# A change to a kernel

A Trainium2 kernel in raw Bass. Each change is traced through the code before it is run; then its result is given, and at the end why.

## The inputs

From the reference program:

~~~python
kernel_name = 'mk_conv_seq_d1_conv_nchw256_4bc06a'
_drawn_inputs = setup_inputs
def setup_inputs(seed: int = 0):
    np.random.seed(seed)
    _w = jnp.asarray
    def _rec_inputs():
        import jax
        import jax.numpy as jnp
        _gk = jax.random.key(seed)
        x = 7.22e-05 + 1 * jax.random.normal(jax.random.fold_in(_gk, 1), (32, 256, 32, 32), jnp.float32)
        return x
    x = _rec_inputs()
    def _L0_conv_setup():
        import jax, jax.numpy as jnp
        import numpy as np
        T_FRAME = 8
        BN_EPS = 1e-05
        def _conv1x1(x_flat, w, b):
            return jnp.einsum('oc,ncp->nop', w, x_flat) + b[None, :, None]
        key = jax.random.key(seed)
        ks = jax.random.split(key, 9)
        N, C, H, W = (32, 256, 32, 32)
        scale = 1.0 / np.sqrt(C)
        return {'x': jax.random.normal(ks[0], (N, C, H, W), dtype=jnp.float32), 'w1': jax.random.normal(ks[1], (C, C), dtype=jnp.float32) * scale, 'b1': jax.random.normal(ks[2], (C,), dtype=jnp.float32) * 0.01, 'w2': jax.random.normal(ks[3], (C, C), dtype=jnp.float32) * scale, 'b2': jax.random.normal(ks[4], (C,), dtype=jnp.float32) * 0.01, 'w0': jax.random.normal(ks[5], (C, C), dtype=jnp.float32) * scale, 'b0': jax.random.normal(ks[6], (C,), dtype=jnp.float32) * 0.01, 'gamma': jax.random.normal(ks[7], (C,), dtype=jnp.float32) * 0.1 + 1.0, 'beta': jax.random.normal(ks[8], (C,), dtype=jnp.float32) * 0.01}
    _L0_conv_all = _L0_conv_setup()
    _L0_conv_in = {k: v for k, v in _L0_conv_all.items() if k in ('w1', 'b1', 'w2', 'b2', 'w0', 'b0', 'gamma', 'beta', )}
    del _L0_conv_all
    return {
        "x": x,
        "L0_conv_w1": _L0_conv_in["w1"],
        "L0_conv_b1": _L0_conv_in["b1"],
        "L0_conv_w2": _L0_conv_in["w2"],
        "L0_conv_b2": _L0_conv_in["b2"],
        "L0_conv_w0": _L0_conv_in["w0"],
        "L0_conv_b0": _L0_conv_in["b0"],
        "L0_conv_gamma": _L0_conv_in["gamma"],
        "L0_conv_beta": _L0_conv_in["beta"],
    }
def setup_inputs(seed=0):
    import zlib
    import numpy as np
    out = dict(_drawn_inputs(seed))
    spreads = {}
    factors = {'L0_conv_b1': 8.0, 'L0_conv_b2': 8.0, 'L0_conv_b0': 8.0, 'L0_conv_beta': 8.0}
    for name, (base, spread) in spreads.items():
        noise = np.random.default_rng([zlib.crc32(name.encode()), seed]).standard_normal(out[name].shape)
        drawn = base * np.exp(spread * noise) if base else spread * noise
        out[name] = jnp.asarray(drawn.astype(out[name].dtype))
    for name, factor in factors.items():
        out[name] = (out[name] * factor).astype(out[name].dtype)
    return out
~~~

## The kernel

This version passes the check below. Parts that the changes do not touch are left out, as marked.

~~~python
from contextlib import ExitStack
import numpy as np
import concourse.bass as bass
from concourse import mybir
from concourse.alu_op_type import AluOpType as ALU
ACT = mybir.ActivationFunctionType
F32 = mybir.dt.float32
F32R = mybir.dt.float32r
AX_X = mybir.AxisListType.X
P = 128
T = 8
SBUF_START = 16640
EPS = 1e-5
STEPS = T - 1
STRIPS = 8
SLOTS = STEPS * STRIPS
BLOCK = 32
CARRY = 4
LAG = 8
HEAD = 12
XRING = 3
LAST = 2
STAGES = 2
N_STRIP = SLOTS
N_PAIR = SLOTS // 4
N_Z = 2 * STEPS
N_VAL = 4 * T
N_SPLIT = 2 * T
N_OUT = 4 * T
CARRIED = 16 * 16
def nth(v, per_video, index):
    return v * per_video + (index + 1)
def values_of_slot(k, last=False):
    step, strip = divmod(k, STRIPS)
    if k == SLOTS - 1:
        return [] if last else [4 * T + j for j in range(4)]
    if step < 2:
        return [4 * (step + 1) + j for j in range(4)] if strip == STRIPS - 1 else []
    return [4 * (step + 1) + 2 * (strip - 4) + j for j in range(2)] if strip in (4, 5) else []
def nth_by_two(v, per_video, index):
    assert per_video % 2 == 0 and index % 2 == 1
    return (v * (per_video // 2) + (index + 1) // 2) * 2
def units_of_slot(k):
    units = [("scores", k)]
    step, strip = divmod(k, STRIPS)
    if strip == STRIPS - 1:
        units += [("z", 2 * (step + 1) + m) for m in range(2)]
    units += [("values", index) for index in values_of_slot(k)]
    return units
BUFFERS = 3
UNITS = [u for k in range(SLOTS) for u in units_of_slot(k)]
assert len(UNITS) % BUFFERS == 0
BUFFER = {u: n % BUFFERS for n, u in enumerate(UNITS)}
def before_in_buffer(unit):
    n = UNITS.index(unit) - BUFFERS
    kind, index = UNITS[n]
    return (kind, index) if n >= 0 else (kind, index - {"scores": N_STRIP, "z": N_Z, "values": N_VAL}[kind])
def out_quarter(k):
    step, eighth = divmod(k - LAG, STRIPS)
    return step, eighth // 4, eighth % 4 // 2, eighth % 2 == 1
def out_tiles(k):
    step, half, m, _ = out_quarter(k)
    if step == 0:
        return [(f, 4 * half + 2 * m + f) for f in range(2)]
    if step > 0:
        return [(step + 1, 4 * (step + 1) + 2 * half + m)]
    frame = step + 1 + STEPS
    return [(frame, 4 * frame + 2 * half + m - N_OUT)]
def conv_attention_norm(nc, x, w1, b1, w2, b2, w0, b0, gamma, beta, out):
    N, C, H, W = x.shape
    HW = H * W
    VIDEOS = N // T
    assert C == 2 * P and HW == STRIPS * P and N % T == 0
    SCALE = float(C) ** -0.5
    CW = C + 2
    HALF = HW // 2
    x_d = x.rearrange("n (c p) h w -> n p c (h w)", p=P)
    out_d = out.rearrange("n (c p) h w -> n p c (h w)", p=P)
    attended_d = nc.dram_tensor("attended", (N, P, 2, HW), F32, kind="Internal").ap()
    with ExitStack() as ctx:
        def sem(name):
            return ctx.enter_context(nc.semaphore(name))
        places = {}
        top = [SBUF_START]
        def sb(name, shape, dt, at=None):
            size = int(np.prod(shape[1:])) * 4
            places[name] = top[0] if at is None else at
            if at is None:
                top[0] += -(-size // 32) * 32
            return nc.alloc_sbuf_tensor_at(name, shape, dt, offset=places[name])
        def psum(name, shape):
            return ctx.enter_context(nc.psum_tensor(name, shape, F32))
        stats = sb("stats", [P, 2, 2 * N, 6], F32)
# ... lines 94 to 106 left out
        scores_done = sem("scores_done")
# ... lines 108 to 112 left out
        flipped = sem("flipped")
        carried = [sem(f"carried{i}") for i in range(2)]
# ... lines 115 to 119 left out
        z_done = sem("z_done")
        z_hi = sem("z_hi")
        z_split = sem("z_split")
        values_done = sem("values_done")
# ... lines 124 to 126 left out
        out_copied = sem("out_copied")
        stats_done = sem("stats_done")
        out_stored = [sem(f"out_stored{i}") for i in range(STAGES)]
# ... lines 130 to 133 left out
        Q = sb("Q", [P, 2, P // BLOCK, 2, STRIPS, BLOCK], F32)
        turned = sb("turned", [P, 2 * P // BLOCK, STRIPS, BLOCK], F32)
        probs = sb("probs", [P, HW], F32)
        stage = sb("stage", [P, STAGES, HALF], F32)
# ... lines 138 to 152 left out
        xh, xl = xs[:, :, 0], xs[:, :, 1]
        zh, zl = zs[:, 0], zs[:, 1]
        vh, vl = vs[:, :, 0], vs[:, :, 1]
        ph, pl = ps[:, :, 0], ps[:, :, 1]
        sp = [psum(f"sp{i}", [P, 2, HALF]) for i in range(BUFFERS)]
        op = [psum(f"op{i}", [P, HALF]) for i in range(2)]
        FRAME = 2 * HW * 4
        homes = [("xs", 0), ("xs", 2), ("vs", 0), ("xs", 4), ("zs", 0), ("Q", 0), ("ps", 0), ("ps", 2)]
        RING = len(homes)
        ROUNDS = N // RING
        assert N % RING == 0
        pairs = [sb(f"pair{i}", [P, 2, 2, HW], F32, at=places[name] + k * FRAME) for i, (name, k) in enumerate(homes)]
        moments = sb("moments", [P, 2, 2], F32)
        varied = sb("varied", [P, 2], F32)
        root = sb("root", [P, 2], F32)
        guess = sb("guess", [P, 2], F32)
        error = sb("error", [P, 2], F32)
        gain = sb("gain", [P, 2], F32)
        offset = sb("offset", [P, 2], F32)
        chain = sem("chain")
        var_ready = sem("var_ready")
        root_ready = sem("root_ready")
        affine_ready = sem("affine_ready")
        pair_loaded = [sem(f"pair_loaded{i}") for i in range(RING)]
        pair_scaled = sem("pair_scaled")
        pair_summed = sem("pair_summed")
        pair_stored = [sem(f"pair_stored{i}") for i in range(RING)]
        w1_s, w2_s, w0_s = [sb(name, [P, 2, C], F32, at=places["Q"] + n * 2 * C * 4)
                            for n, name in enumerate(("w1_s", "w2_s", "w0_s"))]
        def strip_blocks(parts, k):
            first = k % 2 + 8 * (k // 2 % 2)
            return parts[:, first:first - k % 2 + 8:2]
        def strip_of(parts, k):
            blocks = parts.shape[1]
            first = k % 2 + (8 * (k // 2 % 2) if blocks == HALF // BLOCK else 0)
            return parts[:, first:first - k % 2 + 8:2].rearrange("p i j s -> p i (j s)")
        def last_strip(k):
            unit = ("z", 2 * STEPS + k % 2)
            return sp[BUFFER[unit]][:].rearrange("p a (j q) -> p (a j) q", q=P)
        def arrival(k):
            return turned[:] if k // 2 % 2 == 0 else strips_landing[:, (k // 4) % 2]
        landing = sb("landing", [P, XRING, 2, 2, HW], F32, at=places["xs"])[:, :, 1]
        strips_landing = sb("strips_landing", list(ps.shape), F32, at=places["ps"])[:, :, 1]
        def span(a, b):
            return slice(a * P, b * P)
        with nc.Block() as block:
            @block.gpsimd
            def _(pool):
                nc.gpsimd.memset(ident[:], 0.0).then_inc(ident_zero, 1)
                pool.wait_ge(ident_zero, 1)
                nc.gpsimd.affine_select(out=ident[:], in_=ident[:], compare_op=ALU.not_equal, fill=1.0,
                                        base=0, pattern=[[-1, P]], channel_multiplier=1).then_inc(ident_ready, 1)
                def turned_lo_of(v, k):
                    half = (k // 4) % 2
                    pool.wait_ge(turned_hi, nth(v, N_STRIP, k))
                    nc.gpsimd.tensor_tensor(strip_of(pl[:, half], k), strip_of(arrival(k), k),
                                            strip_of(ph[:, half].bitcast(F32), k), ALU.subtract
                                            ).then_inc(turned_split, 1)
                for k in range(CARRY, HEAD):
                    turned_lo_of(0, k - CARRY)
                with pool.Fori(0, VIDEOS - 1) as v:
                    for k in range(HEAD, SLOTS):
                        turned_lo_of(v, k - CARRY)
                    for k in range(HEAD):
                        turned_lo_of(v + 1, k - CARRY)
                for k in range(HEAD, SLOTS + CARRY - LAST):
                    turned_lo_of(VIDEOS - 1, k - CARRY)
            @block.sync
            def _(sp_):
                for dst, src in ((w1_s, w1), (w2_s, w2)):
                    sp_.dma_start(dst[:], src.rearrange("(t p) c -> p t c", p=P)).then_inc(products_loaded, 16)
                sp_.dma_start(w0_s[:], w0.rearrange("(t p) c -> p t c", p=P)).then_inc(weights_loaded, 16)
                with nc.allow_non_contiguous_dma(reason="columns of 256 numbers"):
                    for dst, src in ((b1_c, b1), (b2_c, b2)):
                        sp_.dma_start(dst[:], src.rearrange("(t p) -> p t", p=P)).then_inc(weights_loaded, 16)
                    sp_.dma_start(landing[:, 0], x_d[0]).then_inc(x_loaded, 16)
                    for dst, src in ((b0_c, b0), (gamma_c, gamma), (beta_c, beta)):
                        sp_.dma_start(dst[:], src.rearrange("(t p) -> p t", p=P)).then_inc(columns_loaded, 16)
                def load_x(v, frame):
                    sp_.dma_start(landing[:, frame % T % XRING], x_d[v * T + frame]).then_inc(x_loaded, 16)
                def carry(v, k):
                    sp_.wait_ge(flipped, nth(v, N_STRIP, k))
                    if k // 2 % 2 == 0 and not (isinstance(v, int) and nth(v, N_STRIP, k - 4) <= 0):
                        sp_.wait_ge(turned_split, nth_by_two(v, N_STRIP, k - 4))
                    to = arrival(k)
                    base = to.shape[1] - 2 * P // BLOCK if k // 2 % 2 else 0
                    for i in range(P // BLOCK):
                        for j in range(P // BLOCK):
                            sp_.dma_start(
                                to[BLOCK * j:BLOCK * (j + 1), base + 2 * i:base + 2 * i + 2],
                                Q[BLOCK * i:BLOCK * (i + 1), k // 2 % 2, j]).then_inc(carried[k // 2 % 2], 16)
                def load_pair(n, i):
                    sp_.dma_start(pairs[i][:, 0], attended_d[n]).then_inc(pair_loaded[i], 16)
                    sp_.dma_start(pairs[i][:, 1], x_d[n]).then_inc(pair_loaded[i], 16)
                def slot(v, k, first=False, last=False, tail=False):
                    step, strip = divmod(k, STRIPS)
                    if not tail:
                        if k % 4 == 1:
                            carry(v, k)
                    _, half, m, second = out_quarter(k)
                    if second and not (first and k < LAG):
                        for frame, tile in out_tiles(k):
                            n = v * T + (frame if tile >= 0 else frame - T)
                            sp_.wait_ge(out_copied, nth(v, N_OUT, tile))
                            sp_.dma_start(attended_d[n][:, m, half * HALF:(half + 1) * HALF],
                                          stage[:, tile % STAGES, :]).then_inc(out_stored[tile % STAGES], 16)
                    if k == SLOTS - 5 and not last and not tail:
                        sp_.wait_ge(x_hi, nth(v, N_SPLIT, 2 * 7))
                        load_x(v, T)
                    if strip == STRIPS - 1 and not (last and step == STEPS - 1) and not tail:
                        sp_.wait_ge(z_done, nth(v, N_Z, 2 * (step + 1) + 1))
                        load_x(v, step + 2 if step < STEPS - 1 else T + 1)
                    if k % 4 == 3 and not tail and not (last and k >= SLOTS - LAST):
                        carry(v, k)
                sp_.wait_ge(x_hi, 1)
                load_x(0, 1)
                for k in range(HEAD):
                    slot(0, k, first=True)
                with sp_.Fori(0, VIDEOS - 1) as v:
                    for k in range(HEAD, SLOTS):
                        slot(v, k)
                    for k in range(HEAD):
                        slot(v + 1, k)
                end = VIDEOS - 1
                left = {
                    STRIPS * 6: [(0, [(z_done, nth(end, N_Z, 2 * 6 + 1))])],
                    SLOTS - 2: [(1, [(values_done, nth(end, N_VAL, 4 * 7 + 3))])],
                    SLOTS: [(2, [(out_done, nth(end, N_OUT, 4 * 6 + 3))]),
                            (3, [(scores_done, VIDEOS * N_STRIP)]), (4, [])],
                    SLOTS + 1: [(5, [(carried[0], VIDEOS * N_PAIR * CARRIED),
                                     (carried[1], (VIDEOS * N_PAIR - 1) * CARRIED)])],
                    SLOTS + 4: [(6, [(out_done, nth(end, N_OUT, 4 * 7 + 1))]), (7, [])],
                }
                for k in range(HEAD, SLOTS + LAG):
                    if k < SLOTS:
                        slot(end, k, last=True)
                    else:
                        slot(VIDEOS, k - SLOTS, tail=True)
                    if k == STRIPS * 6:
                        for s in out_stored:
                            sp_.wait_ge(s, 16 * end * N_OUT // STAGES)
                    for i, waits in left.get(k, []):
                        for done, count in waits:
                            sp_.wait_ge(done, count)
                        load_pair(i, i)
                for s in out_stored:
                    sp_.wait_ge(s, 16 * VIDEOS * N_OUT // STAGES)
                with sp_.Fori(1, ROUNDS) as g:
                    for i in range(RING):
                        sp_.wait_ge(pair_stored[i], 16 * g)
                        load_pair(g * RING + i, i)
            @block.tensor
            def _(pe):
                def product(outs, weights, movings, start=True, stop=True):
                    n = len(weights)
                    for c, (w_hi, w_lo) in enumerate(weights):
                        for w, part in ((w_hi, 0), (w_hi, 1), (w_lo, 0)):
                            for h, o in enumerate(outs):
                                mm = nc.tensor.matmul(o, w, movings[c][h][part],
                                                      start=start and c == 0 and part == 0 and w is w_hi,
                                                      stop=stop and c == n - 1 and w is w_lo)
                    return mm
# ... lines 315 to 333 left out
                def wait_buffer(v, unit):
                    kind, index = before_in_buffer(unit)
                    if kind == "scores":
                        if not (isinstance(v, int) and nth(v, N_STRIP, index) <= 0):
                            pe.wait_ge(exp_done, nth(v, N_STRIP, index))
                    elif kind == "z":
                        pe.wait_ge(z_split, nth(v, N_Z, index))
                    else:
                        pe.wait_ge(values_split, nth(v, N_VAL, index))
                def scores(v, k):
                    step, strip = divmod(k, STRIPS)
                    key = max(step - 1, 0) % XRING
                    wait_buffer(v, ("scores", k))
                    if strip == 0:
                        pe.wait_ge(z_split, nth(v, N_Z, 2 * step + 1))
                    a = span(strip, strip + 1)
                    halves = [slice(h * HALF, (h + 1) * HALF) for h in range(2)]
                    product([sp[BUFFER["scores", k]][:, h, :] for h in range(2)],
                            [(zh[:, c, a], zl[:, c, a]) for c in range(2)],
                            [[(xh[:, key, c, s], xl[:, key, c, s]) for s in halves] for c in range(2)]
                            ).then_inc(scores_done, 1)
                def make_z(v, frame):
                    for m in range(2):
                        index = 2 * frame + m
                        q = frame % STEPS % XRING
                        wait_buffer(v, ("z", index))
                        pe.wait_ge(x_split, nth(v, N_SPLIT, 2 * (frame if frame < STEPS else T) + 1))
                        halves = [slice(h * HALF, (h + 1) * HALF) for h in range(2)]
                        product([sp[BUFFER["z", index]][:, h, :] for h in range(2)],
                                [(mh[:, c, span(m, m + 1)], ml[:, c, span(m, m + 1)]) for c in range(2)],
                                [[(xh[:, q, c, s], xl[:, q, c, s]) for s in halves] for c in range(2)]
                                ).then_inc(z_done, 1)
                def make_values(v, indices):
                    for index in indices:
                        frame, j = divmod(index, 4)
                        q = frame % T % XRING
                        wait_buffer(v, ("values", index))
                        pe.wait_ge(x_split, nth(v, N_SPLIT, 2 * frame + 1))
                        for i in range(2):
                            a = span(2 * j + i, 2 * j + i + 1)
                            mm = product([sp[BUFFER["values", index]][:, i, 0:CW]],
                                         [(xh[:, q, c, a], xl[:, q, c, a]) for c in range(2)],
                                         [[(wvh[:, c, :], wvl[:, c, :])] for c in range(2)])
                        mm.then_inc(values_done, 1)
                def turn_last(k):
                    pe.wait_ge(probs_done, VIDEOS * N_STRIP - SLOTS + k + 1)
                    wait_buffer(VIDEOS - 1, ("z", 2 * STEPS + k % 2))
                    for j in range(STRIPS):
                        tr = nc.tensor.transpose(last_strip(k)[:, j, :], probs[:, span(j, j + 1)], ident[:])
                    tr.then_inc(last_turned, 1)
                def attend(v, k, last=False):
                    step, half, m, second = out_quarter(k)
                    for frame, tile in out_tiles(k):
                        if not second:
                            if m == 0:
                                if last and k == LAG - 4:
                                    pe.wait_ge(turned_split, VIDEOS * N_STRIP - LAST)
                                    pe.wait_ge(last_split, LAST)
                                else:
                                    pe.wait_ge(turned_split, nth(v, N_STRIP, STRIPS * step + 4 * half + 3))
                                pe.wait_ge(values_split, nth(v, N_VAL, 4 * (step + 1) + 3 if step >= 0 else -1))
                            if not (isinstance(v, int) and nth(v, N_OUT, tile - 2) <= 0):
                                pe.wait_ge(out_copied, nth(v, N_OUT, tile - 2))
                        gs = range(4 * second, 4 * second + 4)
                        mm = product([op[tile % 2][:].rearrange("p (n s) -> p n s", s=BLOCK)],
# ... lines 399 to 402 left out
                        if second:
                            mm.then_inc(out_done, 1)
                def slot(v, k, first=False, last=False):
                    step, strip = divmod(k, STRIPS)
                    scores(v, k)
                    if strip == STRIPS - 1 and not (last and step == STEPS - 1):
                        make_z(v, step + 1)
                    if last and k == SLOTS - 1:
                        turn_last(k - 1)
                    if not (first and k < LAG):
                        attend(v, k)
                    make_values(v, values_of_slot(k, last))
# ... lines 415 to 431 left out
            def _(act):
                def split_x(v, frame, c):
                    q = frame % T % XRING
                    act.wait_ge(x_loaded, 16 * nth(v, T, frame))
                    nc.scalar.activation(xh[:, q, c, :], landing[:, q, c, :], ACT.Copy).then_inc(x_hi, 1)
                def values_hi_of(v, indices):
                    for index in indices:
                        frame, j = divmod(index, 4)
                        act.wait_ge(values_done, nth(v, N_VAL, index))
                        nc.scalar.activation(vh[:, frame % 2, 2 * j:2 * j + 2, :],
                                             sp[BUFFER["values", index]][:, :, 0:C],
                                             ACT.Copy).then_inc(values_hi, 1)
                def z_hi_of(v, index):
                    for m in range(2):
                        act.wait_ge(z_done, nth(v, N_Z, index + m))
                        nc.scalar.activation(zh[:, m, :], sp[BUFFER["z", index + m]][:].rearrange("p a b -> p (a b)"),
                                             ACT.Identity, bias=u_c[:, m:m + 1]).then_inc(z_hi, 1)
                def turned_hi_of(v, k):
                    act.wait_ge(carried[k // 2 % 2], CARRIED * nth(v, N_PAIR, k // 4))
                    if k % 4 == 0 and not (isinstance(v, int) and v == 0 and k + CARRY - 1 < LAG):
                        act.wait_ge(out_done, nth(v, N_OUT, out_tiles(k + CARRY - 1)[-1][1]))
                    nc.scalar.activation(strip_of(ph[:, (k // 4) % 2], k), strip_of(arrival(k), k), ACT.Copy
                                         ).then_inc(turned_hi, 1)
                def copy_out(v, k):
                    _, _, m, second = out_quarter(k)
                    if second:
                        for _, tile in out_tiles(k):
                            act.wait_ge(out_done, nth(v, N_OUT, tile))
                            if not (isinstance(v, int) and nth(v, N_OUT, tile - STAGES) <= 0):
                                act.wait_ge(out_stored[tile % STAGES],
                                            16 * (v * (N_OUT // STAGES) + (tile - tile % STAGES) // STAGES))
                                act.wait_ge(stats_done, nth(v, N_OUT, tile - STAGES))
                            for r in range(2):
                                copy = nc.scalar.activation(
                                    stage[:, tile % STAGES, span(2 * r, 2 * r + 2)].rearrange(
                                        "p (k i s) -> p i k s", k=2, s=BLOCK),
                                    op[tile % 2][:, span(2 * r, 2 * r + 2)].rearrange(
                                        "p (i k s) -> p i k s", k=2, s=BLOCK),
                                    ACT.Identity, bias=b0_c[:, m:m + 1])
                            copy.then_inc(out_copied, 1)
                def slot(v, k, first=False, last=False):
                    step, strip = divmod(k, STRIPS)
                    if strip in (1, 2):
                        split_x(v, step + 1, strip - 1)
                    if k in (SLOTS - 3, SLOTS - 2) and not last:
                        split_x(v, T, k - (SLOTS - 3))
                    act.wait_ge(shift_done, nth(v, N_STRIP, k))
                    if last and k == SLOTS - 1:
                        act.wait_ge(last_turned, 1)
                    elif not (first and k < 1):
                        act.wait_ge(flipped, nth(v, N_STRIP, k - 1))
                    nc.scalar.activation(probs[:], sp[BUFFER["scores", k]][:].rearrange("p a b -> p (a b)"),
                                         ACT.Exp, bias=shift[:, k % 2:k % 2 + 1],
                                         accum_out=total[:, k % 2:k % 2 + 1]).then_inc(exp_done, 1)
                    if strip == STRIPS - 1 and not (last and step == STEPS - 1):
                        z_hi_of(v, 2 * (step + 1))
                    if k % 4 == 2 and not (first and k < CARRY):
                        turned_hi_of(v, k - CARRY)
                        turned_hi_of(v, k - CARRY + 1)
                    if not (first and k < LAG):
                        copy_out(v, k)
                    values_hi_of(v, values_of_slot(k, last))
                    if k % 4 == 0 and not (first and k < CARRY):
                        turned_hi_of(v, k - CARRY)
                        turned_hi_of(v, k - CARRY + 1)
                for c in range(2):
                    split_x(0, 0, c)
                act.wait_ge(prep_mm, 1)
                nc.scalar.activation(mh[:], sp[0][:, :, 0:C], ACT.Copy, scale=SCALE).then_inc(prep_hi, 1)
                nc.scalar.activation(wvh[:, :, 0:C], sp[1][:, :, 0:C], ACT.Copy).then_inc(prep_hi, 1)
                z_hi_of(-1, 2 * STEPS)
                values_hi_of(-1, values_of_slot(SLOTS - 1))
                act.wait_ge(columns_loaded, 16 * 3)
                for k in range(HEAD):
                    slot(0, k, first=True)
# ... lines 507 to 513 left out
                for k in range(LAG):
                    if k == 0:
                        turned_hi_of(VIDEOS, -4)
                        turned_hi_of(VIDEOS, -3)
                        for n in range(LAST):
                            act.wait_ge(last_turned, n + 1)
                            nc.scalar.activation(strip_blocks(ph[:, 1], SLOTS - LAST + n),
                                                 last_strip(n).rearrange("p j (i s) -> p i j s", s=BLOCK), ACT.Copy
                                                 ).then_inc(last_hi, 1)
                    copy_out(VIDEOS, k)
                act.wait_ge(var_ready, 1)
                nc.scalar.activation(root[:], varied[:], ACT.Sqrt).then_inc(root_ready, 1)
                act.wait_ge(affine_ready, 1)
                def scale(n, i, g):
                    act.wait_ge(pair_loaded[i], 32 * (g + 1))
                    for c in range(2):
                        nc.scalar.activation(pairs[i][:, 0, c, :], pairs[i][:, 0, c, :], ACT.Identity,
                                             bias=offset[:, c:c + 1], scale=gain[:, c:c + 1]).then_inc(pair_scaled, 1)
                def store(n, i):
                    act.wait_ge(pair_summed, 2 * (n + 1))
                    act.dma_start(out_d[n], pairs[i][:, 0]).then_inc(pair_stored[i], 16)
                scale(0, 0, 0)
                for i in range(1, RING):
                    scale(i, i, 0)
                    store(i - 1, i - 1)
                with act.Fori(1, ROUNDS) as g:
                    for i in range(RING):
                        store(g * RING + i - 1, (i - 1) % RING)
                        scale(g * RING + i, i, g)
                store(N - 1, RING - 1)
                for i in range(RING):
                    act.wait_ge(pair_stored[i], 16 * ROUNDS)
            @block.vector
            def _(dve):
                nc.vector.memset(wvh[:, :, CW - 1:CW].bitcast(F32), 0.0)
                nc.vector.memset(wvl[:, :, CW - 1:CW].bitcast(F32), 0.0)
                def split_x(v, frame, c):
                    q = frame % T % XRING
                    dve.wait_ge(x_hi, nth(v, N_SPLIT, 2 * frame + c))
                    nc.vector.tensor_tensor(xl[:, q, c, :], landing[:, q, c, :], xh[:, q, c, :].bitcast(F32),
                                            ALU.subtract).then_inc(x_split, 1)
                def values_lo_of(v, indices):
                    for index in indices:
                        frame, j = divmod(index, 4)
                        values = sp[BUFFER["values", index]]
                        dve.wait_ge(values_hi, nth(v, N_VAL, index))
                        nc.vector.tensor_scalar(r_all[:, frame % T, 2 * j:2 * j + 2], values[:, :, C], r_bias[:], None,
                                                ALU.add)
                        nc.vector.tensor_tensor(vl[:, frame % 2, 2 * j:2 * j + 2, :], values[:, :, 0:C],
                                                vh[:, frame % 2, 2 * j:2 * j + 2, :].bitcast(F32),
                                                ALU.subtract).then_inc(values_split, 1)
                def z_lo_of(v, index):
                    for m in range(2):
                        dve.wait_ge(z_hi, nth(v, N_Z, index + m))
                        nc.vector.scalar_tensor_tensor(
                            out=zl[:, m, :], in0=sp[BUFFER["z", index + m]][:].rearrange("p a b -> p (a b)"),
                            scalar=u_c[:, m:m + 1], in1=zh[:, m, :].bitcast(F32), op0=ALU.add,
                            op1=ALU.subtract).then_inc(z_split, 1)
                def statistics(v, k):
                    _, half, m, second = out_quarter(k)
                    if second:
                        for frame, tile in out_tiles(k):
                            n = (v * T + (frame if tile >= 0 else frame - T)) * 2 + half
                            dve.wait_ge(out_copied, nth(v, N_OUT, tile))
                            nc.vector.bn_stats(stats[:, m, n, :], stage[:, tile % STAGES, :]).then_inc(stats_done, 1)
                def slot(v, k, first=False, last=False):
                    step, strip = divmod(k, STRIPS)
                    two = slice(k % 2, k % 2 + 1)
                    r = r_all[:, step, strip:strip + 1]
                    dve.wait_ge(scores_done, nth(v, N_STRIP, k))
                    nc.vector.tensor_reduce(negmax[:, two], sp[BUFFER["scores", k]][:].rearrange("p a b -> p (a b)"),
                                            AX_X, ALU.max, negate=True).then_inc(max_done, 1)
                    if strip == 0:
                        dve.wait_ge(values_split, nth(v, N_VAL, 4 * step + 3))
                    dve.wait_ge(max_done, nth(v, N_STRIP, k))
                    nc.vector.scalar_tensor_tensor(out=shift[:, two], in0=negmax[:, two], scalar=r, in1=r,
                                                   op0=ALU.subtract, op1=ALU.add).then_inc(shift_done, 1)
                    dve.wait_ge(exp_done, nth(v, N_STRIP, k))
                    nc.vector.reciprocal(inverse[:, two], total[:, two]).then_inc(recip_done, 1)
                    dve.wait_ge(recip_done, nth(v, N_STRIP, k))
                    nc.vector.tensor_scalar(probs[:], probs[:], inverse[:, two], None, ALU.mult).then_inc(probs_done, 1)
                    if last and k >= SLOTS - LAST:
                        statistics(v, k)
                        return
                    dve.wait_ge(probs_done, nth(v, N_STRIP, k))
                    if not (isinstance(v, int) and nth(v, N_PAIR, k // 4 - 1) <= 0):
                        dve.wait_ge(carried[k // 2 % 2], CARRIED * nth(v, N_PAIR, k // 4 - 1))
                    nc.vector.transpose(Q[:, k // 2 % 2, :, k % 2].rearrange("p jj j s -> p j jj s"), probs[:]
                                        ).then_inc(flipped, 1)
                    if strip == STRIPS - 1 and not (last and step == STEPS - 1):
                        z_lo_of(v, 2 * (step + 1))
                    if not (first and k < LAG):
                        statistics(v, k)
                    values_lo_of(v, values_of_slot(k, last))
                    if strip in (1, 2):
                        split_x(v, step + 1, strip - 1)
                    if k in (SLOTS - 3, SLOTS - 2) and not last:
                        split_x(v, T, k - (SLOTS - 3))
                for c in range(2):
                    split_x(0, 0, c)
                dve.wait_ge(prep_mm, 1)
                nc.vector.tensor_scalar(u_c[:], op[0][:, 0:2], SCALE, None, ALU.mult)
                nc.vector.tensor_scalar(r_bias[:], op[0][:, 4:5], SCALE, None, ALU.mult)
                for j in range(2):
                    nc.vector.tensor_scalar(wvh[:, j, C:C + 1], op[0][:, 2 + j:3 + j], SCALE, None, ALU.mult
                                            ).then_inc(prep_hi, 1)
                dve.wait_ge(prep_hi, 4)
                for j in range(2):
                    nc.vector.scalar_tensor_tensor(out=wvl[:, j, C:C + 1], in0=op[0][:, 2 + j:3 + j], scalar=SCALE,
# ... lines 623 to 638 left out
                for n in range(LAST):
                    dve.wait_ge(last_hi, n + 1)
                    nc.vector.tensor_tensor(strip_blocks(pl[:, 1], SLOTS - LAST + n),
                                            last_strip(n).rearrange("p j (i s) -> p i j s", s=BLOCK),
# ... lines 643 to 647 left out
                def link(ins):
                    links[0] += 1
                    ins.then_inc(chain, 1)
                    dve.wait_ge(chain, links[0])
                dve.wait_ge(columns_loaded, 16 * 3)
                dve.wait_ge(stats_done, VIDEOS * N_OUT)
                for c in range(2):
                    link(nc.vector.bn_aggr(moments[:, c, :], stats[:, c, :, :].rearrange("p n s -> p (n s)")))
                nc.vector.tensor_scalar(varied[:], moments[:, :, 1], EPS, None, ALU.add).then_inc(var_ready, 1)
                dve.wait_ge(root_ready, 1)
                link(nc.vector.reciprocal(guess[:], root[:]))
                for _ in range(2):
                    link(nc.vector.tensor_tensor(error[:], guess[:], guess[:], ALU.mult))
                    link(nc.vector.tensor_tensor(error[:], error[:], varied[:], ALU.mult))
                    link(nc.vector.tensor_scalar(error[:], error[:], -0.5, 1.5, ALU.mult, ALU.add))
                    link(nc.vector.tensor_tensor(guess[:], guess[:], error[:], ALU.mult))
                link(nc.vector.tensor_tensor(gain[:], guess[:], gamma_c[:], ALU.mult))
                link(nc.vector.tensor_tensor(error[:], gain[:], moments[:, :, 0], ALU.mult))
                nc.vector.tensor_tensor(offset[:], beta_c[:], error[:], ALU.subtract).then_inc(affine_ready, 1)
                with dve.Fori(0, ROUNDS) as g:
                    for i in range(RING):
                        for c in range(2):
                            dve.wait_ge(pair_scaled, 2 * (g * RING + i) + c + 1)
                            nc.vector.tensor_tensor(pairs[i][:, 0, c, :], pairs[i][:, 0, c, :], pairs[i][:, 1, c, :],
                                                    ALU.add).then_inc(pair_summed, 1)
_INS = ["x", "L0_conv_w1", "L0_conv_b1", "L0_conv_w2", "L0_conv_b2", "L0_conv_w0", "L0_conv_b0", "L0_conv_gamma",
        "L0_conv_beta"]
def kernel(**inputs):
    import numpy as _np
# ... lines 677 to 681 left out
    for name in _INS:
        a = _np.ascontiguousarray(inputs[name])
        arrays[f"in_{name}_dram"] = a
        args.append(nc.dram_tensor(f"in_{name}_dram", a.shape, _mybir.dt.from_np(a.dtype), kind="ExternalInput").ap())
    y = nc.dram_tensor("out_0_dram", inputs["x"].shape, _mybir.dt.float32, kind="ExternalOutput").ap()
# ... lines 687 to 690 left out
~~~

## The check

Each version is built for the chip and then run in the instruction-level simulator with its race detector on. The run must end, and the outputs must be finite and agree with the reference within bounds. A version can fail by a data race, a semaphore race, a deadlock, NaN or inf, wrong values, a read of memory that it has not written, or a refusal by the build. The simulator fills memory that was never written with NaN and refuses most reads of bytes that still belong to an earlier tile.

## Change 1, to the kernel above

~~~diff
--- before.py
+++ after.py
@@ -162,6 +162,18 @@
         ROUNDS = N // RING
         assert N % RING == 0
         pairs = [sb(f"pair{i}", [P, 2, 2, HW], F32, at=places[name] + k * FRAME) for i, (name, k) in enumerate(homes)]
+        first_frames = [N - 2, N - 1, 0, N - 3, 1, 2, 3, 4]
+        SHIFT = sum(n >= N - 3 for n in first_frames)
+        def frame_of(g, i):
+            return first_frames[i] if isinstance(g, int) and g == 0 else g * RING + i - SHIFT
+        def loads_of(g, i):
+            return 2 * (g + 1) - {0: 2, 1: 2, 3: 1}.get(i, 0)
+        def kept_at(v, tile):
+            left = VIDEOS * N_OUT - nth(v, N_OUT, tile) if isinstance(v, int) else N_OUT
+            return 1 if left < 4 else 0 if left < 8 else None
+        def out_place(v, tile, half, m):
+            i = kept_at(v, tile)
+            return stage[:, tile % STAGES, :] if i is None else pairs[i][:, 0, m, half * HALF:(half + 1) * HALF]
         moments = sb("moments", [P, 2, 2], F32)
         varied = sb("varied", [P, 2], F32)
         root = sb("root", [P, 2], F32)
@@ -174,6 +186,7 @@
         root_ready = sem("root_ready")
         affine_ready = sem("affine_ready")
         pair_loaded = [sem(f"pair_loaded{i}") for i in range(RING)]
+        x_rebuilt = sem("x_rebuilt")
         pair_scaled = sem("pair_scaled")
         pair_summed = sem("pair_summed")
         pair_stored = [sem(f"pair_stored{i}") for i in range(RING)]
@@ -215,8 +228,19 @@
                         turned_lo_of(v, k - CARRY)
                     for k in range(HEAD):
                         turned_lo_of(v + 1, k - CARRY)
+                def rebuild_x(i, done, count):
+                    pool.wait_ge(done, count)
+                    q = homes[i][1] // 2
+                    for c in range(2):
+                        nc.gpsimd.tensor_tensor(pairs[i][:, 1, c, :], xh[:, q, c, :].bitcast(F32),
+                                                xl[:, q, c, :].bitcast(F32), ALU.add).then_inc(x_rebuilt, 1)
                 for k in range(HEAD, SLOTS + CARRY - LAST):
+                    if k == STRIPS * 6:
+                        rebuild_x(0, z_done, nth(VIDEOS - 1, N_Z, 2 * 6 + 1))
                     turned_lo_of(VIDEOS - 1, k - CARRY)
+                    if k == SLOTS - 1:
+                        rebuild_x(1, values_done, nth(VIDEOS - 1, N_VAL, 4 * 7 + 3))
+                rebuild_x(3, scores_done, VIDEOS * N_STRIP)
             @block.sync
             def _(sp_):
                 for dst, src in ((w1_s, w1), (w2_s, w2)):
@@ -241,28 +265,30 @@
                             sp_.dma_start(
                                 to[BLOCK * j:BLOCK * (j + 1), base + 2 * i:base + 2 * i + 2],
                                 Q[BLOCK * i:BLOCK * (i + 1), k // 2 % 2, j]).then_inc(carried[k // 2 % 2], 16)
-                def load_pair(n, i):
+                def load_pair(n, i, x=True):
                     sp_.dma_start(pairs[i][:, 0], attended_d[n]).then_inc(pair_loaded[i], 16)
-                    sp_.dma_start(pairs[i][:, 1], x_d[n]).then_inc(pair_loaded[i], 16)
-                def slot(v, k, first=False, last=False, tail=False):
+                    if x:
+                        sp_.dma_start(pairs[i][:, 1], x_d[n]).then_inc(pair_loaded[i], 16)
+                def slot(v, k, first=False, last=False):
                     step, strip = divmod(k, STRIPS)
-                    if not tail:
-                        if k % 4 == 1:
-                            carry(v, k)
+                    if k % 4 == 1:
+                        carry(v, k)
                     _, half, m, second = out_quarter(k)
                     if second and not (first and k < LAG):
                         for frame, tile in out_tiles(k):
                             n = v * T + (frame if tile >= 0 else frame - T)
                             sp_.wait_ge(out_copied, nth(v, N_OUT, tile))
+                            if kept_at(v, tile) is not None:
+                                continue
                             sp_.dma_start(attended_d[n][:, m, half * HALF:(half + 1) * HALF],
                                           stage[:, tile % STAGES, :]).then_inc(out_stored[tile % STAGES], 16)
-                    if k == SLOTS - 5 and not last and not tail:
+                    if k == SLOTS - 5 and not last:
                         sp_.wait_ge(x_hi, nth(v, N_SPLIT, 2 * 7))
                         load_x(v, T)
-                    if strip == STRIPS - 1 and not (last and step == STEPS - 1) and not tail:
+                    if strip == STRIPS - 1 and not (last and step == STEPS - 1):
                         sp_.wait_ge(z_done, nth(v, N_Z, 2 * (step + 1) + 1))
                         load_x(v, step + 2 if step < STEPS - 1 else T + 1)
-                    if k % 4 == 3 and not tail and not (last and k >= SLOTS - LAST):
+                    if k % 4 == 3 and not (last and k >= SLOTS - LAST):
                         carry(v, k)
                 sp_.wait_ge(x_hi, 1)
                 load_x(0, 1)
@@ -275,32 +301,27 @@
                         slot(v + 1, k)
                 end = VIDEOS - 1
                 left = {
-                    STRIPS * 6: [(0, [(z_done, nth(end, N_Z, 2 * 6 + 1))])],
-                    SLOTS - 2: [(1, [(values_done, nth(end, N_VAL, 4 * 7 + 3))])],
                     SLOTS: [(2, [(out_done, nth(end, N_OUT, 4 * 6 + 3))]),
-                            (3, [(scores_done, VIDEOS * N_STRIP)]), (4, [])],
+                            (4, [(scores_done, VIDEOS * N_STRIP)])],
                     SLOTS + 1: [(5, [(carried[0], VIDEOS * N_PAIR * CARRIED),
-                                     (carried[1], (VIDEOS * N_PAIR - 1) * CARRIED)])],
+                                     (carried[1], (VIDEOS * N_PAIR - 1) * CARRIED)]),
+                                (3, [(x_rebuilt, 6)])],
                     SLOTS + 4: [(6, [(out_done, nth(end, N_OUT, 4 * 7 + 1))]), (7, [])],
                 }
                 for k in range(HEAD, SLOTS + LAG):
                     if k < SLOTS:
                         slot(end, k, last=True)
-                    else:
-                        slot(VIDEOS, k - SLOTS, tail=True)
-                    if k == STRIPS * 6:
+                    if k == SLOTS:
                         for s in out_stored:
-                            sp_.wait_ge(s, 16 * end * N_OUT // STAGES)
+                            sp_.wait_ge(s, 16 * (VIDEOS * N_OUT - 8) // STAGES)
                     for i, waits in left.get(k, []):
                         for done, count in waits:
                             sp_.wait_ge(done, count)
-                        load_pair(i, i)
-                for s in out_stored:
-                    sp_.wait_ge(s, 16 * VIDEOS * N_OUT // STAGES)
+                        load_pair(frame_of(0, i), i, x=i != 3)
                 with sp_.Fori(1, ROUNDS) as g:
                     for i in range(RING):
                         sp_.wait_ge(pair_stored[i], 16 * g)
-                        load_pair(g * RING + i, i)
+                        load_pair(frame_of(g, i), i)
             @block.tensor
             def _(pe):
                 def product(outs, weights, movings, start=True, stop=True):
@@ -453,17 +474,20 @@
                     nc.scalar.activation(strip_of(ph[:, (k // 4) % 2], k), strip_of(arrival(k), k), ACT.Copy
                                          ).then_inc(turned_hi, 1)
                 def copy_out(v, k):
-                    _, _, m, second = out_quarter(k)
+                    _, half, m, second = out_quarter(k)
                     if second:
                         for _, tile in out_tiles(k):
                             act.wait_ge(out_done, nth(v, N_OUT, tile))
-                            if not (isinstance(v, int) and nth(v, N_OUT, tile - STAGES) <= 0):
+                            place = out_place(v, tile, half, m)
+                            if kept_at(v, tile) is not None:
+                                act.wait_ge(x_rebuilt, 2 * kept_at(v, tile) + m + 1)
+                            elif not (isinstance(v, int) and nth(v, N_OUT, tile - STAGES) <= 0):
                                 act.wait_ge(out_stored[tile % STAGES],
                                             16 * (v * (N_OUT // STAGES) + (tile - tile % STAGES) // STAGES))
                                 act.wait_ge(stats_done, nth(v, N_OUT, tile - STAGES))
                             for r in range(2):
                                 copy = nc.scalar.activation(
-                                    stage[:, tile % STAGES, span(2 * r, 2 * r + 2)].rearrange(
+                                    place[:, span(2 * r, 2 * r + 2)].rearrange(
                                         "p (k i s) -> p i k s", k=2, s=BLOCK),
                                     op[tile % 2][:, span(2 * r, 2 * r + 2)].rearrange(
                                         "p (i k s) -> p i k s", k=2, s=BLOCK),
@@ -524,23 +548,27 @@
                 act.wait_ge(var_ready, 1)
                 nc.scalar.activation(root[:], varied[:], ACT.Sqrt).then_inc(root_ready, 1)
                 act.wait_ge(affine_ready, 1)
-                def scale(n, i, g):
-                    act.wait_ge(pair_loaded[i], 32 * (g + 1))
+                act.wait_ge(out_copied, VIDEOS * N_OUT)
+                def scale(g, i):
+                    if not (isinstance(g, int) and loads_of(g, i) == 0):
+                        act.wait_ge(pair_loaded[i], 16 * loads_of(g, i))
                     for c in range(2):
                         nc.scalar.activation(pairs[i][:, 0, c, :], pairs[i][:, 0, c, :], ACT.Identity,
                                              bias=offset[:, c:c + 1], scale=gain[:, c:c + 1]).then_inc(pair_scaled, 1)
-                def store(n, i):
-                    act.wait_ge(pair_summed, 2 * (n + 1))
-                    act.dma_start(out_d[n], pairs[i][:, 0]).then_inc(pair_stored[i], 16)
-                scale(0, 0, 0)
+                def store(g, i):
+                    act.wait_ge(pair_summed, 2 * (g * RING + i + 1))
+                    act.dma_start(out_d[frame_of(g, i)], pairs[i][:, 0]).then_inc(pair_stored[i], 16)
+                scale(0, 0)
                 for i in range(1, RING):
-                    scale(i, i, 0)
-                    store(i - 1, i - 1)
+                    scale(0, i)
+                    store(0, i - 1)
                 with act.Fori(1, ROUNDS) as g:
-                    for i in range(RING):
-                        store(g * RING + i - 1, (i - 1) % RING)
-                        scale(g * RING + i, i, g)
-                store(N - 1, RING - 1)
+                    store(g - 1, RING - 1)
+                    scale(g, 0)
+                    for i in range(1, RING):
+                        store(g, i - 1)
+                        scale(g, i)
+                store(ROUNDS - 1, RING - 1)
                 for i in range(RING):
                     act.wait_ge(pair_stored[i], 16 * ROUNDS)
             @block.vector
@@ -575,7 +603,7 @@
                         for frame, tile in out_tiles(k):
                             n = (v * T + (frame if tile >= 0 else frame - T)) * 2 + half
                             dve.wait_ge(out_copied, nth(v, N_OUT, tile))
-                            nc.vector.bn_stats(stats[:, m, n, :], stage[:, tile % STAGES, :]).then_inc(stats_done, 1)
+                            nc.vector.bn_stats(stats[:, m, n, :], out_place(v, tile, half, m)).then_inc(stats_done, 1)
                 def slot(v, k, first=False, last=False):
                     step, strip = divmod(k, STRIPS)
                     two = slice(k % 2, k % 2 + 1)
@@ -664,6 +692,7 @@
                 link(nc.vector.tensor_tensor(gain[:], guess[:], gamma_c[:], ALU.mult))
                 link(nc.vector.tensor_tensor(error[:], gain[:], moments[:, :, 0], ALU.mult))
                 nc.vector.tensor_tensor(offset[:], beta_c[:], error[:], ALU.subtract).then_inc(affine_ready, 1)
+                dve.wait_ge(x_rebuilt, 6)
                 with dve.Fori(0, ROUNDS) as g:
                     for i in range(RING):
                         for c in range(2):
~~~

### Trace

1. Hunks in order.
 - Helpers: `first_frames` = [30,31,0,29,1,2,3,4], `SHIFT` = 3, `frame_of`, `loads_of`, `kept_at`, `out_place`.
 - New semaphore `x_rebuilt`.
 - Pool: `rebuild_x` for pairs 0, 1 and 3.
 - Sync: `load_pair` may skip x; `tail` is removed; kept tiles are not stored; the `left` table and `out_stored` waits change; loads go by `frame_of`.
 - ACT `copy_out`: new place and new wait. ACT `scale`/`store`: indexed by (g, i), plus a wait on `out_copied`.
 - DVE: `statistics` reads `out_place`; a wait `x_rebuilt` 6 precedes the last loop.

2. Frame coverage. N=32, VIDEOS=4, RING=8, ROUNDS=4. Round 0 takes 30,31,0,29,1,2,3,4. Round g takes 8g+i-3: 5..12, 13..20, 21..28. Every frame occurs once. In the ACT loop `store(g - 1, RING - 1)` at g=1 is an expression, so the formula gives 0+7-3 = 4, equal to `first_frames[7]`. The last `store(ROUNDS - 1, RING - 1)` gives 28 and waits `pair_summed` 64, which is 32 pairs times 2.

3. Which tiles are kept? `left` = 128 - nth. For v=3, tiles 24..27 give 7..4, so pair 0; for v=4, tiles -4..-1 give 3..0, so pair 1. `out_tiles` puts tiles 24..27 in frame 6 at k=48..55 (n=30), and -4..-1 in frame 7 in the tail (n=31). These match `first_frames[0]` and `[1]`. A loop value v gives `left`=32, hence None; the loop reaches at most v+1=3 with k<12, whose tiles are at most 3, so no kept tile is missed there.

4. Does the rebuilt x belong to the right frame? `homes[i][1] // 2` is 0, 1, 2 for pairs 0, 1, 3. In video 3 the ring holds frame 6 at q=0, frame 7 at q=1 and frame 5 at q=2, being global 30, 31, 29. Each ring place is 2 FRAME bytes, with xh first and xl second, so `pairs[i][:, 1, c, :]` is exactly the bytes of `xl[:, q, c, :]`. The add is elementwise on identical bytes; hi plus lo gives x up to rounding of xl. Operands are SBUF and bitcast to F32, legal on GpSimd.

5. Are PE reads of q=0 over before pair 0 is altered? Values of frame 6 are at k=44,45, z 12/13 at k=47. Step 6 scores use key 5%3=2. The Pool waits `z_done` 3*14+14 = 56, the last z. The Trainium skill's TensorE page says matmuls complete in program order, so the earlier values reads are covered. PE waited for `x_split` first, so the ACT and DVE writes of xh and xl precede the Pool reads as well. `load_x(v, T)` is skipped when last, so no landing returns to q=0.

6. q=1: frame 7 is read by values at k=52,53; `values_done` 3*32+32 = 128 is the last. Frame 4 scores ended at k=47. q=2: `scores_done` 224 is all scores. Both are closed.

7. ACT overwrites xh with kept tiles. Is the Pool's read of xh done? At k=49 (half 0, m=0) ACT waits `x_rebuilt` 1; at k=51 (m=1) it waits 2. In the tail, k=1 waits 3, k=3 waits 4. Pool increments are 1,2 for pair 0 by c, then 3,4 for pair 1. m selects the same c block, so the write follows the read of that block. PE reads are ordered transitively through the Pool's wait. The four (m, half) regions are disjoint, so no WAR wait on statistics is needed, and the shape [128,512] equals a stage slice.

8. Could the Pool stall in a cycle? Before `turned_lo_of(3, 44)` it waits for `z_done` 56 from PE slot 47. Up to that slot PE attend needs `turned_split` only up to strip 39, and `carry(45)` needs strip 41. Those subtractions are already in the Pool's past. Before strips 52,53 it waits `values_done` from slot 53; PE attend at k=52 needs strip 47, issued at Pool k=51. Tail attend needs 220 (through strip 51, before rebuild 1) and then 222 (after). `rebuild_x(3)` follows strip 53, whose `turned_hi` needs `carried[0]` from `carry(53)`, issued by sync before its tail. No cycle.

9. Sync tail. Stores now total 128-8 = 120, four fewer per stage parity, so 60 each: 16*120//2 = 960 matches. That wait stands at k=56 ahead of every load, so `attended_d[29]`, stored by k=47, and all earlier frames are landed. Removed waits: `out_copied` 125..128 and `out_stored` 1024. What relied on them? Pair 5 over Q has its own `carried` waits (all flips carried; the last two strips never enter Q). Pairs 6 and 7 cover `ps` half 0 (half = 4 FRAME = 32768 B), whose last readers make tiles 28, 29: `out_done` 126. Pair 2 waits 124, pair 4 now carries the `scores_done` wait that pair 3 used to give it. Nothing leaned on the removed ones.

10. Pair 3's load writes xh q=2 after `x_rebuilt` 6, so after both Pool reads, and leaves `[:, 1]` to the rebuilt x. Sync waiting for 6 at k=57 rests on ACT's `turned_hi_of(VIDEOS, -3)`, which waits `out_done` 124 and `carried`, both independent of sync's later work.

11. Load counts. Pair 0: 0 at g=0, then 2 loads, and `loads_of(1,0)` = 2 → 32. Pair 3: 1 → 16, then 3 → 48. Pair 1 is as pair 0; the others 2 → 32, 4 → 64. Each count is everything issued so far, since the next load waits `pair_stored` 16g; no partial count can meet it.

12. First use by scale of pair 0: ACT waits `out_copied` 128, so its own writes are complete. bn_stats reads are ordered by `stats_done` 128 before `affine_ready`; statistics still increments for kept tiles. DVE adds wait `pair_scaled` and `x_rebuilt` 6, covering the Pool's writes. Later loads into pairs 0/1 follow `pair_stored`, which follows the DVE sums.

13. `out_copied` for kept tiles still releases PE's op banks and the statistics. For kept tiles ACT skips the `stats_done`/`out_stored` waits, and there stage is not written. The left-out ACT and DVE loops calling slot for the last video are unseen; sync and Pool print int VIDEOS-1, and no printed line contradicts the same there. The SBUF total does not grow.

14. Weighing: no fault is found. The riskiest new access is ACT writing tile 24 over `xh` q=0 while attention still runs; `act.wait_ge(x_rebuilt, 2 * kept_at(v, tile) + m + 1)` behind the Pool's `z_done` 56 closes it. The residual risk lies in the unseen loops. The forecast is a pass.

Verdict before the run: it passes the check (chance of passing: 88 in 100).

### Result

The version passed the check.

## Why change 1 passed

A near version failed with a data race:

~~~text
RaceCondition: Single-core race (core 0)
WRITE(strips_landing_94) without proper synchronization with prior op READ(ps_55) which is PE instruction #7736, but this WRITE is only synchronized with PE instructions through #7734. The current op is SDMA packets on HWDGE queue of SP (qSPDynamicHW) engines 0,1,2,3,4,5,6,7,8,9,10,11,12,13,14,15 (#1904 on engine 0).
Prior Instruction I-6505 :  PE Matmult out=[dt.float32@op1_set:[[512, 128], [1, 512]]] in=[dt.float32r@ps_55_set+4224:[[16384, 128], [256, 16], [1, 32]], dt.float32r@vs_54_set+1152:[[8192, 128], [1, 128]]] start_tensor_calc=False stop_tensor_calc=False tile_size=(128, 128) tile_position=(0, 0) 
[cut]
~~~

From that version to this one:

~~~diff
--- before.py
+++ after.py
@@ -277,8 +277,8 @@
                     if second and not (first and k < LAG):
                         for frame, tile in out_tiles(k):
+                            n = v * T + (frame if tile >= 0 else frame - T)
+                            sp_.wait_ge(out_copied, nth(v, N_OUT, tile))
                             if kept_at(v, tile) is not None:
                                 continue
-                            n = v * T + (frame if tile >= 0 else frame - T)
-                            sp_.wait_ge(out_copied, nth(v, N_OUT, tile))
                             sp_.dma_start(attended_d[n][:, m, half * HALF:(half + 1) * HALF],
                                           stage[:, tile % STAGES, :]).then_inc(out_stored[tile % STAGES], 16)
~~~

The easiest place to break is the second pair of strips. `carry` waits for `turned_split` only when `k // 2 % 2 == 0`. At k=51 it writes `strips_landing`, which shares bytes with `pl`, half (51//4)%2 = 0. PE still reads that half for strips 40..43 in `attend` at k=48..51, which ends with tile 25.

`flipped` for strip 51 orders only up to `scores(51)`, which PE issues before `attend(51)`. The order comes from `sp_.wait_ge(out_copied, nth(v, N_OUT, tile))` in the same sync slot, before `carry`: it waits for 3*32+26 = 122, which ACT reaches only after `out_done` of tile 25. The original kernel relied on the same line. This version runs it before `continue`, although tile 25 is no longer stored.

The near version put `continue` first. Its message names a WRITE of `strips_landing` against a PE read at `ps_55_set+4224`, which is 128 elements into the low part of half 0, with PE ordered through #7734 but not #7736. The strip is likely 51: of the slots whose wait was skipped (k=49, 51, 53, 55), only k=51 carries into `strips_landing` afterwards.

The rule, from the code and the message: a DMA write over a matmul operand needs a wait that implies that the matmul has finished.

On a chip. No chip run of this version is shown, and a pass in the simulator leaves that open.

The trace in hindsight. The forecast was right, but the trace never tested the access that decides the case. No step examines `carry(3, 51)` writing `strips_landing` while `attend` reads `pl`. Step 13 says `out_copied` "still releases PE's op banks and the statistics" and leaves out its role in sync; of the sync waits on `out_copied`, step 9 treats only the removed ones, 125..128.

Step 10 is false in "`turned_hi_of(VIDEOS, -3)`, which waits `out_done` 124": the test is `if k % 4 == 0`, so the preceding call with -4 waits for 124. The order stands.

Steps 7, 9, 11 and 12 close other new accesses, and their counts (960, 126, 48) recount correctly. Step 13 rested on left-out last-video loops; the pass settles that doubt for the simulator.

To carry over. When a change drops a DMA store from an issuing queue, check what the wait in front of that store also orders for later DMAs on the queue, above all writes into buffers that alias matmul operands.
